# A change to a kernel

A Trainium2 kernel in raw Bass. Each change is traced through the code before it is run; then its result is given, and at the end why.

## The inputs

From the reference program:

~~~python
kernel_name = 'mk_gnn_ffn_d1_gnn_r32_57d9bd'
~~~

The reference program's inputs, by name, type and shape:

~~~text
x: float32 [3125, 256]
src: int32 [53125]
dst: int32 [53125]
edge_type_16: int32 [53125]
edge_weight1: float32 [53125, 1]
L0_gnn_weight: float32 [16, 256, 256]
L0_ffn_Wr: float32 [256, 8]
L0_ffn_br: float32 [8]
L0_ffn_W1: float32 [8, 256, 512]
L0_ffn_b1: float32 [8, 512]
L0_ffn_W2: float32 [8, 512, 256]
L0_ffn_b2: float32 [8, 256]
L0_ffn_gamma: float32 [256]
L0_ffn_beta: float32 [256]
~~~

## The kernel

This version passes the check below. Parts that the changes do not touch are left out, as marked.

~~~python
import numpy as np
import concourse.bass as bass
from concourse import mybir
from contextlib import ExitStack
F32 = mybir.dt.float32
F32R = mybir.dt.float32r
I32 = mybir.dt.int32
U32 = mybir.dt.uint32
ALU = mybir.AluOpType
ACT = mybir.ActivationFunctionType
AX = mybir.AxisListType
P = 128
N_NODES, D = 3125, 256
N_RELS = 16
N_EDGES = 53125
N_EXPERTS, D_FF, TOP_K = 8, 512, 2
LN_EPS = 1e-5
CAPACITY = float(-(-N_NODES * 5 // (4 * N_EXPERTS)))
KH = D // P
NT = -(-N_NODES // P)
LAST = N_NODES - (NT - 1) * P
TROW = N_RELS * D
NCG = TROW // 512
CHUNK = 512
NCH = -(-N_EDGES // CHUNK)
CT = CHUNK // P
TAIL = N_EDGES - (NCH - 1) * CHUNK
SLOTS = 4
WIN = 64
# ... lines 30 to 35 stand in the diff
NQ = TOP_K * NF
NU = NQ // 2
# ... lines 38 to 43 stand in the diff
    table = nc.dram_tensor("table", [NT * P * N_RELS, D], F32, kind="Internal").ap()
    table_tiles = table.rearrange("(t p r) d -> t p (r d)", p=P, r=N_RELS)
    ctx = ExitStack()
    with ctx:
        base = [16512]
        def region(nbytes):
            at = base[0]
# ... lines 51 to 53 left out
        def at(name, shape, dtype, offset):
            return nc.alloc_sbuf_tensor_at(name, shape, dtype, offset=offset)
        def sb(name, shape, dtype=F32):
            return at(name, shape, dtype, region(4 * int(np.prod(shape[1:]))))
        def sem(name):
            return ctx.enter_context(nc.semaphore(name))
        x = sb("x", [P, NT, D])
        acc = sb("acc", [P, KH, ACOLS])
        ident = sb("ident", [P, P])
        minus_half = sb("minus_half", [P, LG])
        eps = sb("eps", [P, LG])
        gamma = sb("gamma", [P, D])
        beta = sb("beta", [P, D])
        wr = sb("wr", [P, KH, N_EXPERTS])
        b1t = sb("b1t", [P, N_EXPERTS * NF])
        b1s = sb("b1s", [P, NQ])
        stat = sb("stat", [P, LG, 6])
# ... lines 71 to 79 stand in the diff
        iota = sb("iota", [P, WIN])
        idx_col = sb("idx_col", [P, NCH, CT], I32)
        norm_col = sb("norm_col", [P, NCH, CT])
        idx_now = sb("idx_now", [P, SLOTS, CT], I32)
        w0_row = sb("w0_row", [1, NCH + 1], I32)
# ... lines 85 to 91 stand in the diff
        r_big = region(65536)
        w_hi = at("w_hi", [P, NCG, KH, 512], F32R, r_big)
        w_lo = at("w_lo", [P, NCG, KH, 512], F32R, r_big + 32768)
        w1_hi = at("w1_hi", [P, TOP_K, KH, D_FF], F32R, r_big)
        w1_lo = at("w1_lo", [P, TOP_K, KH, D_FF], F32R, r_big + 8192)
        w2_hi = at("w2_hi", [P, NQ, D], F32R, r_big + 16384)
# ... lines 98 to 104 stand in the diff
        z = at("z", [P, 2, 2, D], F32, r_cols)
        r_sel = region(4096)
        sel = at("sel", [P, SLOTS, CT, WIN], F32, r_sel)
# ... lines 108 to 110 left out
        t_stage = at("t_stage", [P, 2, TROW], F32, r_stage)
        xl = at("xl", [P, 2 * NG, D], F32, r_stage)
        fb_iota = at("fb_iota", [P, NFB, FBW], F32, r_stage + 1600)
# ... lines 114 to 117 left out
        src_rows = at("src_rows", [NCH, CHUNK], I32, r_gather)
        rel_rows = at("rel_rows", [NCH, CHUNK], I32, r_gather + 2048)
        dst_rows = at("dst_rows", [NCH, CHUNK], I32, r_gather + 4096)
        norm_rows = at("norm_rows", [NCH, CHUNK], F32, r_gather + 6144)
# ... lines 122 to 127 left out
        b1_rows = sb("b1_rows", [N_EXPERTS * NF, P])
        w0_rows = sb("w0_rows", [NCH, 2])
        ones = sb("ones", [P, P])
        mean_sum = sb("mean_sum", [P, KH, NT])
# ... lines 132 to 136 left out
        w_cols = sb("w_cols", [P, TOP_K])
        b2c = sb("b2c", [P, D])
# ... lines 139 to 147 stand in the diff
        x_zeroed, rows_filled, ident_ready = sem("x_zeroed"), sem("rows_filled"), sem("ident_ready")
        pool_step = sem("pool_step")
        consts_ready = sem("consts_ready")
        whi_ready, wlo_even, wlo_odd = sem("whi_ready"), sem("wlo_even"), sem("wlo_odd")
        stat_ready, mv_ready, rstd_ready, xn_ready = sem("stat_ready"), sem("mv_ready"), sem("rstd_ready"), sem("xn_ready")
        tp_ready, hthi_ready, htlo_ready = sem("tp_ready"), sem("hthi_ready"), sem("htlo_ready")
        mm_done, even_out, odd_out = sem("mm_done"), sem("even_out"), sem("odd_out")
        t_written = [sem("t_written0"), sem("t_written1")]
        edge_math, dve_meta, meta_tp, meta_copied = sem("edge_math"), sem("dve_meta"), sem("meta_tp"), sem("meta_copied")
        idx_copied, acc_zeroed = sem("idx_copied"), sem("acc_zeroed")
        idx_now_ready = sem("idx_now_ready")
        gathered = [sem(f"gathered{k}") for k in range(SLOTS)]
        sel_ready, chunk_summed, acc_added = sem("sel_ready"), sem("chunk_summed"), sem("acc_added")
# ... lines 161 to 166 stand in the diff
        mean_ready, logits_ready, route, exp_done = sem("mean_ready"), sem("logits_ready"), sem("route"), sem("exp_done")
        idx_ready = sem("idx_ready")
        w1_got = [sem(f"w1_got{e}") for e in range(TOP_K)]
        w2_got = [sem(f"w2_got{e}") for e in range(TOP_K)]
        b2_got = sem("b2_got")
        wts_ready, wcol_ps, wcol_ready, b2_ps, b2_ready = (
            sem("wts_ready"), sem("wcol_ps"), sem("wcol_ready"), sem("b2_ps"), sem("b2_ready"))
        b1_tp, b1t_ready, b1s_ready = sem("b1_tp"), sem("b1t_ready"), sem("b1s_ready")
# ... lines 175 to 181 left out
        fin_step = sem("fin_step")
        out_written = [sem("out_written0"), sem("out_written1")]
        block = ctx.enter_context(nc.Block())
        def nop_waits(engine):
            engine.nop(nofuse=True)
        def flat(a):
            return a.rearrange("(c e) -> c e", e=CHUNK)
        @block.sync
# ... lines 190 to 201 stand in the diff
            sp.dma_start(x[full:LAST, NT - 1, :], x_in[(NT - 1) * P + full:N_NODES, :]).then_inc(x_in_sem, 16)
            def store_table(t, b):
# ... lines 204 to 213 stand in the diff
                sp.dma_start(w1_raw[:, k, :, :], w1_in.rearrange("e (h p) f -> e p h f", p=P)[e]
                             ).then_inc(w1_got[k], 16)
                sp.dma_start(w2_raw[:, k * NF:(k + 1) * NF, :], w2_in.rearrange("e (j p) d -> e p j d", p=P)[e]
                             ).then_inc(w2_got[k], 16)
                sp.dma_start(b2_pair[0:1, k, :], b2_in[bass.ds(e, 1), :]).then_inc(b2_got, 16)
            def store_out(gi, b, full_group):
                sp.wait_ge(o_ready, gi + 1)
# ... lines 221 to 233 left out
        def _(pool):
            steps = [0]
            def after(ins):
                steps[0] += 1
                ins.then_inc(pool_step, 1)
                pool.wait_ge(pool_step, steps[0])
            nc.gpsimd.memset(x[:, NT - 1, :], 0.0).then_inc(x_zeroed, 1)
            pool.wait_ge(x_zeroed, 1)
            lo = NCH // 32 * 32
# ... lines 243 to 252 left out
            def rstd_pool(var, out_ap, n, half, ready, step_at):
                nc.gpsimd.tensor_tensor(var_eps[:, 0:n], var, eps[:, 0:n], ALU.add).then_inc(pool_step, 1)
                pool.wait_ge(pool_step, step_at)
                nc.gpsimd.tensor_tensor(out_ap, var_eps[:, 0:n], half, ALU.pow).then_inc(ready, 1)
# ... lines 257 to 259 left out
            for c in range(1, NCG, 2):
                pool.wait_ge(w_in_sem[c], 16 * KH)
                pool.wait_ge(whi_ready, c + 1)
                nc.gpsimd.tensor_tensor(w_lo[:, c, :, :], w_raw[:, c, :, :], w_hi[:, c, :, :].bitcast(F32),
                                        ALU.subtract).then_inc(wlo_odd, 1)
            pool.wait_ge(mv_ready, 2)
            pool.wait_ge(rstd_ready, 1)
# ... lines 267 to 272 stand in the diff
            base_steps = steps[0]
            def rstd_tile(t, b):
# ... lines 275 to 283 left out
            nc.gpsimd.memset(acc[:], 0.0).then_inc(acc_zeroed, 1)
            pool.wait_ge(edges_in, 4 * 3 * 16)
            nc.gpsimd.tensor_copy(srcf_rows[:], src_rows[:])
            nc.gpsimd.tensor_copy(relf_rows[:], rel_rows[:])
# ... lines 288 to 294 stand in the diff
                nop_waits(pool)
                for j in range(CT):
# ... lines 297 to 306 left out
            for k in range(SLOTS):
                pool.wait_ge(gathered[k], 64 * (NCH // SLOTS))
            pool.wait_ge(chunk_summed, NCH + SLOTS)
            missed = pool.value_load(w0_row[0:1, NCH:NCH + 1], min_val=0, max_val=1)
            with pool.If(missed):
                with pool.Fori(0, NCH) as c:
                    pool.wait_ge(fb_summed, c * NFB)
                    nc.gpsimd.tensor_copy(idx_now[:, 0, :], idx_col[:, bass.ds(c, 1), :].rearrange("p a b -> p (a b)")
                                          ).then_inc(fb_step, 1)
# ... lines 316 to 340 stand in the diff
                                        ).then_inc(xlb_ready, 1)
            def rstd_out(gi, b, n, step_at):
# ... lines 343 to 345 left out
            def finish(gi, b, n):
# ... lines 347 to 349 left out
                bc = lambda a: a[:].unsqueeze(1).to_broadcast([P, n, D])
                nc.gpsimd.tensor_tensor(ob, zb, bc(gamma), ALU.mult).then_inc(fin_step, 1)
                pool.wait_ge(fin_step, gi * 2 + 1)
# ... lines 353 to 359 stand in the diff
                pool.wait_ge(w2hi_ready, k + 1)
                half = slice(k * NF, k * NF + NF)
                nc.gpsimd.tensor_tensor(w2_lo[:, half, :], w2_raw[:, half, :], w2_hi[:, half, :].bitcast(F32),
                                        ALU.subtract).then_inc(w2lo_ready, 1)
            pool.wait_ge(b2_ready, 1)
            pool.wait_ge(bc_in, 32)
            pool.wait_ge(xl_ready, NT)
            add_b2(0, 2)
            base_steps = steps[0]
# ... lines 369 to 383 left out
            step(12, 0)
            finish(12, 0, 1)
# ... lines 386 to 405 stand in the diff
            def evacuate(t, b, c):
                act.wait_ge(mm_done, t * NCG + (c + 1))
                nc.scalar.activation(t_stage[:, b, c * 512:(c + 1) * 512], bank[c % 4][:], ACT.Copy
                                     ).then_inc(even_out, 1)
            act.wait_ge(w_in_sem[0], 16 * KH)
            nc.scalar.activation(w_hi[:, 0, :, :], w_raw[:, 0, :, :], ACT.Copy).then_inc(whi_ready, 1)
            hi_part(0, 0)
# ... lines 413 to 434 stand in the diff
            act.wait_ge(meta_tp, 1)
            nc.scalar.activation(idx_col[:], tile_cols(5), ACT.Copy).then_inc(idx_copied, 1)
# ... lines 437 to 468 stand in the diff
            act.wait_ge(route, 10)
            nc.scalar.activation(rt[:, 8, :], rt[:, 6, :], ACT.Exp, bias=rt[:, 7, 0:1], accum_out=rt[:, 9, 0:1]
                                 ).then_inc(exp_done, 1)
            act.wait_ge(route, 14)
            nc.scalar.activation(rt[:, 13, 0:TOP_K], rt[:, 11, 0:TOP_K], ACT.Exp, bias=rt[:, 12, 0:1],
                                 accum_out=rt[:, 14, 0:1]).then_inc(exp_done, 1)
            act.wait_ge(idx_ready, 1)
            for k in range(TOP_K):
# ... lines 477 to 483 stand in the diff
            for k in range(TOP_K):
                act.wait_ge(w2s_ready, k + 1)
                half = slice(k * NF, k * NF + NF)
                nc.scalar.activation(w2_hi[:, half, :], w2_raw[:, half, :], ACT.Copy).then_inc(w2hi_ready, 1)
# ... lines 488 to 509 left out
        def _(dve):
# ... lines 511 to 514 left out
            def stats(t, b):
                nc.vector.bn_stats(stat[:, 0, :], x[:, bass.ds(t, 1), :].rearrange("p a d -> p (a d)")
                                   ).then_inc(stat_ready, 1)
                dve.wait_ge(stat_ready, t + 1)
                nop_waits(dve)
                nc.vector.bn_aggr(mv1[:, b, :], stat[:, 0, :]).then_inc(mv_ready, 1)
            def norm(t, b):
                dve.wait_ge(rstd_ready, t + 1)
                dve.wait_ge(tp_ready, t)
                nc.vector.tensor_scalar(xn[:], x[:, bass.ds(t, 1), :].rearrange("p a d -> p (a d)"),
                                        mv1[:, b, 0:1], rstd1[:, bass.ds(t, 1)],
                                        ALU.subtract, ALU.mult).then_inc(xn_ready, 1)
            def lo_part(t, b):
                dve.wait_ge(hthi_ready, t + 1)
                nc.vector.tensor_tensor(ht_lo[:, b, :], bank[4][:, 0:D], ht_hi[:, b, :].bitcast(F32), ALU.subtract
                                        ).then_inc(htlo_ready, 1)
            def evacuate(t, b, c):
                dve.wait_ge(mm_done, t * NCG + (c + 1))
                nc.vector.tensor_copy(t_stage[:, b, c * 512:(c + 1) * 512], bank[c % 4][:]).then_inc(odd_out, 1)
# ... lines 534 to 555 stand in the diff
                evacuate(t, b, 3)
                evacuate(t, b, 5)
# ... lines 558 to 566 stand in the diff
                ins.then_inc(dve_meta, 1)
                dve.wait_ge(dve_meta, meta[0])
            dve.wait_ge(edge_math, 1)
            after(nc.vector.tensor_reduce(w0_rows[:, 0:1], dstf_rows[:], AX.X, ALU.min))
            after(nc.vector.tensor_scalar(pos_rows[:], dstf_rows[:], w0_rows[:, 0:1], None, ALU.subtract))
            after(nc.vector.tensor_scalar(srcf_rows[:], dstf_rows[:], float(NO_NODE // 2), None, ALU.is_lt))
# ... lines 573 to 578 stand in the diff
            dve.wait_ge(meta_tp, 3)
            nc.vector.tensor_copy(rel_pos[:], tile_cols(6)).then_inc(meta_copied, 1)
            dve.wait_ge(meta_tp, 4)
            nc.vector.tensor_copy(dst_col[:], tile_cols(5)).then_inc(meta_copied, 1)
            dve.wait_ge(meta_tp, 5)
            nc.vector.tensor_copy(w0_row[:, 0:NCH], bank[4][0:1, 256:256 + NCH]).then_inc(meta_copied, 1)
            nc.vector.tensor_scalar(w0_row[:, NCH:NCH + 1], bank[4][0:1, 256 + NCH:257 + NCH], 0.5, None, ALU.is_gt
                                    ).then_inc(meta_copied, 1)
# ... lines 587 to 618 stand in the diff
                    dve.wait_ge(fb_added, done)
                    filled += n
                nc.vector.scalar_tensor_tensor(out=fb_norm[:], in0=rel_pos[:], scalar=float(WIN), in1=norm_col[:],
                                               op0=ALU.is_ge, op1=ALU.mult).then_inc(fb_added, 1)
                done += 1
                dve.wait_ge(fb_added, done)
                with dve.Fori(0, NCH) as c:
                    with dve.Fori(0, NFB) as w:
# ... lines 627 to 633 left out
                        for h in range(KH):
                            cols = acc[:, h, bass.ds(w * FBW, FBW)]
# ... lines 636 to 683 stand in the diff
            dve.wait_ge(logits_ready, 1)
            dve.wait_ge(consts_in, 48)
            routed(V.tensor_tensor(rt[:, 0, :], bank[5][0:1, 0:N_EXPERTS], br[:], ALU.add))
# ... lines 687 to 779 left out
            step(12, 0)
            norm_out(12, 0, 1)
        @block.tensor
        def _(pe):
            pe.sem_inc(chunk_summed, SLOTS)
            pe.sem_inc(acc_tp, 2)
            pe.sem_inc(ffn2_done, 2)
            mm = nc.tensor.matmul
            def split_product(out_ap, a_hi, a_lo, b_hi, b_lo, first, last):
                mm(out_ap, a_lo, b_hi, start=first, stop=False)
                mm(out_ap, a_hi, b_lo, start=False, stop=False)
                return mm(out_ap, a_hi, b_hi, start=False, stop=last)
            def transposes(t, ready, src, bank_ap, done):
                pe.wait_ge(ready, t + 1)
                for h in range(KH):
                    last = nc.tensor.transpose(bank_ap[:, h * P:(h + 1) * P], src[:, h * P:(h + 1) * P], ident[:])
                last.then_inc(done, 1)
            def tile_a(t, b, last=False):
                pe.wait_ge(htlo_ready, t + 1)
                for c in range(NCG):
                    if c == NCG // 2 and not last:
                        transposes(t + 1, xn_ready, xn, bank[4], tp_ready)
                    pe.wait_ge(wlo_even if c % 2 == 0 else wlo_odd, c // 2 + 1)
                    pe.wait_ge(even_out if c % 2 == 0 else odd_out, t * (NCG // 2) + (c // 2 + 1))
                    for kh in range(KH):
                        rows = slice(kh * P, (kh + 1) * P)
                        done = split_product(bank[c % 4][:], ht_hi[:, b, rows], ht_lo[:, b, rows],
                                             w_hi[:, c, kh, :], w_lo[:, c, kh, :], kh == 0, kh == KH - 1)
                    done.then_inc(mm_done, 1)
# ... lines 809 to 814 left out
            def to_columns(rows, b, done):
                for j in range(CT):
                    last = nc.tensor.transpose(bank[b][:, j * NCH:(j + 1) * NCH], rows[:, j * P:(j + 1) * P],
                                               ident[0:NCH, 0:NCH])
                last.then_inc(done, 1)
# ... lines 820 to 826 stand in the diff
            pe.wait_ge(consts_ready, 1)
            mm(bank[4][0:1, 256:256 + NCH], w0_rows[:, 0:1], ident[0:NCH, 0:NCH], start=True, stop=True)
            mm(bank[4][0:1, 256 + NCH:257 + NCH], w0_rows[:, 1:2], ones[0:NCH, 0:1], start=True, stop=True
               ).then_inc(meta_tp, 1)
            pe.wait_ge(meta_copied, 5)
# ... lines 832 to 839 stand in the diff
                    for h in range(KH):
                        for j in range(CT):
# ... lines 842 to 849 stand in the diff
                        pe.wait_ge(fb_gathered, c * 64 + 64)
                        pe.wait_ge(fb_sel_ready, c * NFB + w + 1)
                        for h in range(KH):
                            for j in range(CT):
# ... lines 854 to 875 stand in the diff
                last = mm(bank[5][0:1, 0:N_EXPERTS], mean[:, h:h + 1], wr[:, h, :], start=h == 0, stop=h == KH - 1)
            last.then_inc(logits_ready, 1)
            pe.wait_ge(wts_ready, TOP_K)
            mm(bank[5][:, 16:16 + TOP_K], ones[0:1, :], rt[:, 15, 0:TOP_K], start=True, stop=True).then_inc(wcol_ps, 1)
# ... lines 880 to 897 left out
            def ffn2(gi, b, n):
                pe.wait_ge(glo_ready, gi * NU + (NU + 2))
                for s in range(n):
                    pe.wait_ge(z_ready, gi * 2 + (s + 1))
                    for q in range(NQ):
                        rows = slice(s * P, (s + 1) * P)
# ... lines 904 to 933 left out
~~~

## The check

Each version is built for the chip and then run in the instruction-level simulator with its race detector on. The run must end, and the outputs must be finite and agree with the reference within bounds. A version can fail by a data race, a semaphore race, a deadlock, NaN or inf, wrong values, a read of memory that it has not written, or a refusal by the build. The simulator fills memory that was never written with NaN and refuses most reads of bytes that still belong to an earlier tile. The race detector takes semaphore waits and drains, with what follows from them, as order. Queue order serves between TensorE's matmuls and transposes, except in the row-tile case below; on another engine it does not order a compute instruction's write after an earlier compute instruction's read, whatever the distance. It also counts as data races, when nothing orders them, two engines on one PSUM bank and 32-partition quadrant, reads included; two matmuls from different row tiles of one tiling mode into one bank and quadrant; and two Pool instructions in which different Q7 cores both read or both write the same 16 partitions, the cores being counted from each operand's start partition. A wait on an engine's compute instruction covers its earlier compute instructions. Most reads of SBUF or PSUM bytes last written under another tensor's name are refused, padding included.

## Change 1, to the kernel above

~~~diff
--- before.py
+++ after.py
@@ -30,6 +30,8 @@
 NO_NODE = 1 << 20
 FBW = 400
 NFB = -(-NT * P // FBW)
+NIT = NCH // SLOTS
+LAG = 3
 TG = 2 * P
 NG = -(-NT * P // TG)
 NF = D_FF // P
@@ -38,6 +40,7 @@
 ACOLS = NG * TG
 LG = 5
 NLG = NT // LG
+NEWTON = 11
 assert NT % 2 == 1 and NT == NLG * LG and NCH % SLOTS == 0 and NG == 13
 def gnn_ffn(nc, x_in, src_in, dst_in, rel_in, norm_in, w_in, wr_in, br_in, w1_in, b1_in, w2_in, b2_in,
             gamma_in, beta_in, out):
@@ -71,9 +74,10 @@
         mv1 = sb("mv1", [P, 2, 2])
         var_eps = sb("var_eps", [P, LG])
         rstd1 = sb("rstd1", [P, NT])
-        mv2 = sb("mv2", [P, NT, 2])
-        rstd2 = sb("rstd2", [P, NT])
-        mv2_now = sb("mv2_now", [P, LG, 2])
+        mv2 = sb("mv2", [P, 2])
+        root = sb("root", [P, 3])
+        thr_i = sb("thr_i", [NCH, 2], I32)
+        thr = sb("thr", [NCH, 2])
         mv3 = sb("mv3", [P, 2, 2, 2])
         rstd3 = sb("rstd3", [P, 2 * NG])
         iota_i = sb("iota_i", [P, WIN], I32)
@@ -85,7 +89,7 @@
         xn = sb("xn", [P, D])
         ht_hi = sb("ht_hi", [P, 2, D], F32R)
         ht_lo = sb("ht_lo", [P, 2, D], F32R)
-        acc_stage = sb("acc_stage", [P, 3, D])
+        acc_stage = sb("acc_stage", [P, D])
         xs_hi = sb("xs_hi", [P, 2, KH, TG], F32R)
         xs_lo = sb("xs_lo", [P, 2, KH, TG], F32R)
         g = sb("g", [P, 2, 2, TG])
@@ -98,7 +102,6 @@
         w2_lo = at("w2_lo", [P, NQ, D], F32R, r_big + 24576)
         g_hi = at("g_hi", [P, 2, NQ, TG], F32R, r_big + 32768)
         g_lo = at("g_lo", [P, 2, NQ, TG], F32R, r_big + 49152)
-        xn_group = at("xn_group", [P, LG, D], F32, r_big)
         r_cols = region(4096)
         rel_pos = at("rel_pos", [P, NCH, CT], F32, r_cols)
         dst_col = at("dst_col", [P, NCH, CT], F32, r_cols + 1664)
@@ -139,9 +142,7 @@
         br = sb("br", [1, N_EXPERTS])
         pos_rows = at("pos_rows", [NCH, CHUNK], F32, r_gather + 2048)
         miss_rows = at("miss_rows", [NCH, CHUNK], F32, r_gather)
-        RING = [0, 1, 0, 1, 2]
         bank = [ctx.enter_context(nc.psum_tensor(f"bank{i}", [P, 512], F32)) for i in range(8)]
-        ACC_BANKS, XL_BANKS = [bank[0], bank[1], bank[5]], [bank[2], bank[3], bank[6]]
         x0_in, x_in_sem, edges_in, consts_in = sem("x0_in"), sem("x_in"), sem("edges_in"), sem("consts_in")
         bc_in = sem("bc_in")
         w_in_sem = [sem(f"w_in{c}") for c in range(NCG)]
@@ -161,6 +162,8 @@
         fb_step, fb_sel_ready, fb_summed, fb_added, fb_gathered = (
             sem("fb_step"), sem("fb_sel_ready"), sem("fb_summed"), sem("fb_added"), sem("fb_gathered"))
         acc_final = sem("acc_final")
+        newton, xl_read = sem("newton"), sem("xl_read")
+        xn2_ready = sem("xn2_ready")
         staged, acc_tp, x1_ready = sem("staged"), sem("acc_tp"), sem("x1_ready")
         stat2_ready, mv2_ready, rstd2_ready = sem("stat2_ready"), sem("mv2_ready"), sem("rstd2_ready")
         xng_ready, xl_tp, xlt_ready, xl_ready = sem("xng_ready"), sem("xl_tp"), sem("xlt_ready"), sem("xl_ready")
@@ -190,12 +193,15 @@
         def _(sp):
             sp.dma_start(x[:, 0, :], x_in[0:P, :]).then_inc(x0_in, 16)
             for c in range(NCG):
+                if c == NCG // 2:
+                    sp.dma_start(x[:, 1:3, :], x_in[P:3 * P, :].rearrange("(t p) d -> p t d", p=P)).then_inc(x0_in, 16)
                 for kh in range(KH):
                     sp.dma_start(w_raw[:, c, kh, :].rearrange("p (r o) -> p r o", r=2),
                                  w_in[2 * c:2 * c + 2, kh * P:(kh + 1) * P, :].rearrange("r p o -> p r o")
                                  ).then_inc(w_in_sem[c], 16)
-            sp.dma_start(x[:, 1:NT - 1, :],
-                         x_in[P:(NT - 1) * P, :].rearrange("(t p) d -> p t d", p=P)).then_inc(x_in_sem, 16)
+            sp.wait_ge(w_in_sem[NCG - 1], 16 * KH)
+            sp.dma_start(x[:, 3:NT - 1, :],
+                         x_in[3 * P:(NT - 1) * P, :].rearrange("(t p) d -> p t d", p=P)).then_inc(x_in_sem, 16)
             sp.wait_ge(x_zeroed, 1)
             full = LAST // 16 * 16
             sp.dma_start(x[0:full, NT - 1, :], x_in[(NT - 1) * P:(NT - 1) * P + full, :]).then_inc(x_in_sem, 16)
@@ -204,10 +210,16 @@
                 sp.wait_ge(even_out, NCG // 2 * (t + 1) + 2)
                 sp.wait_ge(odd_out, NCG // 2 * (t + 1) + 2)
                 sp.dma_start(table_tiles[t], t_stage[:, b, :]).then_inc(t_written[b], 16)
+            def store_table_in_parts(t, b):
+                for n in range(NCG // 2):
+                    sp.wait_ge(even_out, NCG // 2 * t + n + 3)
+                    sp.wait_ge(odd_out, NCG // 2 * t + n + 3)
+                    part = slice(n * 1024, (n + 1) * 1024)
+                    sp.dma_start(table_tiles[t][:, part], t_stage[:, b, part]).then_inc(t_written[b], 16)
             with sp.Fori(0, NT // 2) as i:
                 for b in range(2):
                     store_table(2 * i + b, b)
-            store_table(NT - 1, 0)
+            store_table_in_parts(NT - 1, 0)
             sp.wait_ge(idx_ready, 1)
             for k in range(TOP_K):
                 e = sp.value_load(top_i[0:1, k:k + 1], min_val=0, max_val=N_EXPERTS - 1)
@@ -267,6 +279,7 @@
             steps[0] += 1
             rstd_pool(mv1[:, 1, 1:2], rstd1[:, 1:2], 1, minus_half[:, 0:1], rstd_ready, steps[0])
             nc.gpsimd.memset(ones[:], 1.0)
+            nc.gpsimd.iota(thr_i[:, 0:1], [[0, 1]], base=0, channel_multiplier=1)
             nc.gpsimd.iota(iota_i[:], [[1, WIN]], base=0, channel_multiplier=0).then_inc(consts_ready, 1)
             pool.wait_ge(consts_ready, 1)
             nc.gpsimd.tensor_copy(iota[:], iota_i[:]).then_inc(consts_ready, 1)
@@ -288,7 +301,7 @@
             after(nc.gpsimd.tensor_copy(dstf_rows[:], dst_rows[:]))
             after(nc.gpsimd.tensor_scalar(idxf_rows[:], srcf_rows[:], float(N_RELS), 0.0, ALU.mult, ALU.add))
             nc.gpsimd.tensor_tensor(idxf_rows[:], idxf_rows[:], relf_rows[:], ALU.add).then_inc(edge_math, 1)
-            pool.wait_ge(t_written[0], 16 * (NT // 2 + 1))
+            pool.wait_ge(t_written[0], 16 * (NT // 2 + NCG // 2))
             pool.wait_ge(t_written[1], 16 * (NT // 2))
             pool.wait_ge(meta_tp, 4)
             def gather(slot, signal):
@@ -316,25 +329,6 @@
                     pool.wait_ge(fb_step, c + 1)
                     gather(0, fb_gathered)
                     pool.wait_ge(fb_gathered, c * 64 + 64)
-            base_steps = steps[0]
-            def rstd_group(gi):
-                pool.wait_ge(mv2_ready, gi + 1)
-                pool.wait_ge(rstd2_ready, gi)
-                rstd_pool(mv2[:, bass.ds(gi * LG, LG), 1], rstd2[:, bass.ds(gi * LG, LG)], LG, minus_half[:],
-                          rstd2_ready, gi + (base_steps + 1))
-            def keep_xl(gi):
-                for j in range(LG):
-                    pool.wait_ge(xng_ready, gi * LG + j + 1)
-                    last = nc.gpsimd.tensor_copy(xl[:, bass.ds(gi * LG + j, 1), :].rearrange("p a b -> p (a b)"),
-                                                 xn_group[:, j, :])
-                    last.then_inc(xl_ready, 1)
-            pool.wait_ge(acc_final, 1)
-            rstd_group(0)
-            with pool.Fori(0, NLG - 1) as gi:
-                rstd_group(gi + 1)
-                keep_xl(gi)
-            keep_xl(NLG - 1)
-            steps[0] = base_steps + NLG
             def add_b2(gi, n):
                 cols = xl[:, bass.ds(gi * 2, n), :]
                 nc.gpsimd.tensor_tensor(cols, cols, b2c[:].unsqueeze(1).to_broadcast([P, n, D]), ALU.add
@@ -353,7 +347,7 @@
                 nc.gpsimd.tensor_tensor(ob, ob, bc(beta), ALU.add).then_inc(fin_step, 1)
                 pool.wait_ge(fin_step, gi * 2 + 2)
                 nc.gpsimd.tensor_tensor(ob, ob, x[:, bass.ds(gi * 2, n), :], ALU.add).then_inc(o_ready, 1)
-            pool.wait_ge(xlt_ready, KH * (NT + 2))
+            pool.wait_ge(xlt_ready, KH * NT)
             nc.gpsimd.tensor_copy(xs_hi[:, 0, :, :], acc[:, :, 0:TG]).then_inc(xshi_ready, 1)
             nc.gpsimd.tensor_copy(xs_hi[:, 1, :, :], acc[:, :, TG:2 * TG]).then_inc(xshi_ready, 1)
             for k in range(TOP_K):
@@ -386,20 +380,7 @@
         @block.scalar
         def _(act):
             act.sem_inc(even_out, 2)
-            act.sem_inc(xlt_ready, 2 * KH)
             act.sem_inc(gelu_done, NU)
-            act.wait_ge(rows_filled, 4)
-            for rows, src in ((src_rows, src_in), (rel_rows, rel_in), (dst_rows, dst_in),
-                              (norm_rows, norm_in.rearrange("e one -> (e one)"))):
-                lo, full = NCH // 32 * 32, NCH - 1
-                act.dma_start(rows[0:lo, :], flat(src[0:lo * CHUNK])).then_inc(edges_in, 16)
-                act.dma_start(rows[lo:full, :], flat(src[lo * CHUNK:full * CHUNK])).then_inc(edges_in, 16)
-                act.dma_start(rows[full:NCH, 0:TAIL], src[full * CHUNK:N_EDGES].unsqueeze(0)).then_inc(edges_in, 16)
-            act.dma_start(b1_rows[:], b1_in.rearrange("e (j p) -> (e j) p", p=P)).then_inc(consts_in, 16)
-            act.dma_start(wr[:], wr_in.rearrange("(h p) e -> p h e", p=P)).then_inc(consts_in, 16)
-            act.dma_start(br[:], br_in.unsqueeze(0)).then_inc(consts_in, 16)
-            act.dma_start(gamma[:], gamma_in.unsqueeze(0).to_broadcast([P, D])).then_inc(bc_in, 16)
-            act.dma_start(beta[:], beta_in.unsqueeze(0).to_broadcast([P, D])).then_inc(bc_in, 16)
             def hi_part(t, b):
                 act.wait_ge(tp_ready, t + 1)
                 nc.scalar.activation(ht_hi[:, b, :], bank[4][:, 0:D], ACT.Copy).then_inc(hthi_ready, 1)
@@ -413,22 +394,34 @@
             for c in range(1, NCG):
                 act.wait_ge(w_in_sem[c], 16 * KH)
                 nc.scalar.activation(w_hi[:, c, :, :], w_raw[:, c, :, :], ACT.Copy).then_inc(whi_ready, 1)
-            act.wait_ge(wlo_even, NCG // 2)
-            act.wait_ge(wlo_odd, NCG // 2)
+                if c in (3, 5, 7):
+                    evacuate(0, 0, c - 3)
+            hi_part(1, 1)
+            evacuate(0, 0, 6)
+            act.wait_ge(rows_filled, 4)
+            for rows, src in ((src_rows, src_in), (rel_rows, rel_in), (dst_rows, dst_in),
+                              (norm_rows, norm_in.rearrange("e one -> (e one)"))):
+                lo, full = NCH // 32 * 32, NCH - 1
+                act.dma_start(rows[0:lo, :], flat(src[0:lo * CHUNK])).then_inc(edges_in, 16)
+                act.dma_start(rows[lo:full, :], flat(src[lo * CHUNK:full * CHUNK])).then_inc(edges_in, 16)
+                act.dma_start(rows[full:NCH, 0:TAIL], src[full * CHUNK:N_EDGES].unsqueeze(0)).then_inc(edges_in, 16)
+            act.dma_start(b1_rows[:], b1_in.rearrange("e (j p) -> (e j) p", p=P)).then_inc(consts_in, 16)
+            act.dma_start(wr[:], wr_in.rearrange("(h p) e -> p h e", p=P)).then_inc(consts_in, 16)
+            act.dma_start(br[:], br_in.unsqueeze(0)).then_inc(consts_in, 16)
+            act.dma_start(gamma[:], gamma_in.unsqueeze(0).to_broadcast([P, D])).then_inc(bc_in, 16)
+            act.dma_start(beta[:], beta_in.unsqueeze(0).to_broadcast([P, D])).then_inc(bc_in, 16)
             def tile_a(t, b, last=False):
-                if isinstance(t, int):
-                    act.wait_ge(t_written[b], 16 * (t // 2))
-                else:
-                    act.wait_ge(t_written[b], t * 8 - 8 * b)
+                act.wait_ge(t_written[b], t * 8 - 8 * b)
                 evacuate(t, b, 0)
                 evacuate(t, b, 2)
                 if not last:
                     hi_part(t + 1, 1 - b)
                 evacuate(t, b, 4)
                 evacuate(t, b, 6)
-            with act.Fori(0, NT // 2) as i:
-                for b in range(2):
-                    tile_a(2 * i + b, b)
+            with act.Fori(0, (NT - 3) // 2) as i:
+                tile_a(2 * i + 1, 1)
+                tile_a(2 * i + 2, 0)
+            tile_a(NT - 2, 1)
             tile_a(NT - 1, 0, last=True)
             def tile_cols(b):
                 return bank[b][:, 0:CT * NCH].rearrange("p (j c) -> p c j", j=CT)
@@ -437,32 +430,46 @@
             act.wait_ge(meta_tp, 2)
             nc.scalar.activation(norm_col[:], tile_cols(7), ACT.Copy).then_inc(meta_copied, 1)
             act.wait_ge(idx_copied, 1)
-            with act.Fori(0, NCH // SLOTS) as i:
+            def place_indices(i):
                 for k in range(SLOTS):
                     act.wait_ge(gathered[k], i * 64)
                     nc.scalar.activation(idx_now[:, k, :], idx_col[:, bass.ds(i * SLOTS + k, 1), :].rearrange(
                         "p a b -> p (a b)"), ACT.Copy).then_inc(idx_now_ready, 1)
+            def stage(t):
+                act.wait_ge(acc_tp, t)
+                nc.scalar.activation(acc_stage[:].rearrange("p (h n) -> p h n", h=KH),
+                                     acc[:, :, bass.ds(t * P, P)], ACT.Copy).then_inc(staged, 1)
+            def keep(t):
+                act.wait_ge(xn2_ready, t + 1)
+                nc.scalar.activation(xl[:, bass.ds(t, 1), :].rearrange("p a d -> p (a d)"), xn[:], ACT.Copy
+                                     ).then_inc(xl_ready, 1)
+                act.wait_ge(xl_tp, t + 1)
+                for h in range(KH):
+                    nc.scalar.activation(acc[:, h, bass.ds(t * P, P)], bank[3][:, h * P:(h + 1) * P], ACT.Copy,
+                                         accum_out=mean_sum[:, h, bass.ds(t, 1)]).then_inc(xlt_ready, 1)
+            act.wait_ge(meta_copied, 5)
+            general = act.value_load(w0_row[0:1, NCH:NCH + 1], min_val=0, max_val=1)
+            with act.If(general):
+                with act.Fori(0, NIT) as i:
+                    place_indices(i)
+                act.wait_ge(acc_final, 1)
+                with act.Fori(0, NT) as t:
+                    stage(t)
+                    keep(t)
+            with act.Else():
+                with act.Fori(0, LAG) as i:
+                    place_indices(i)
+                with act.Fori(0, NIT - LAG) as t:
+                    place_indices(t + LAG)
+                    act.wait_ge(acc_added, t * SLOTS + (LAG * SLOTS + 2))
+                    stage(t)
+                    keep(t)
+                act.wait_ge(acc_added, NCH + 2)
+                for t in range(NIT - LAG, NT):
+                    stage(t)
+                    keep(t)
             act.wait_ge(b1_tp, 1)
             nc.scalar.activation(b1t[:], bank[4][:, 0:N_EXPERTS * NF], ACT.Copy).then_inc(b1t_ready, 1)
-            def stage(t, s):
-                act.wait_ge(acc_tp, t + 1)
-                nc.scalar.activation(acc_stage[:, s, :].rearrange("p (h n) -> p h n", h=KH),
-                                     acc[:, :, bass.ds(t * P, P)], ACT.Copy).then_inc(staged, 1)
-            def transposed(t, j):
-                act.wait_ge(xl_tp, t + 1)
-                for h in range(KH):
-                    nc.scalar.activation(acc[:, h, bass.ds(t * P, P)], XL_BANKS[RING[j]][:, h * P:(h + 1) * P], ACT.Copy,
-                                         accum_out=mean_sum[:, h, bass.ds(t, 1)]).then_inc(xlt_ready, 1)
-            act.wait_ge(acc_final, 1)
-            for j in range(LG):
-                stage(j, RING[j])
-            with act.Fori(0, NLG - 1) as gi:
-                for j in range(LG):
-                    stage(gi * LG + (LG + j), RING[j])
-                for j in range(LG):
-                    transposed(gi * LG + j, j)
-            for j in range(LG):
-                transposed((NLG - 1) * LG + j, j)
             act.wait_ge(route, 3)
             nc.scalar.activation(rt[:, 2, :], rt[:, 0, :], ACT.Exp, bias=rt[:, 1, 0:1], accum_out=rt[:, 3, 0:1]
                                  ).then_inc(exp_done, 1)
@@ -477,7 +484,6 @@
                 e = act.value_load(top_i[0:1, k:k + 1], min_val=0, max_val=N_EXPERTS - 1)
                 nc.scalar.activation(b1s[:, k * NF:(k + 1) * NF], b1t[:, bass.ds(e * NF, NF)], ACT.Copy
                                      ).then_inc(b1s_ready, 1)
-            act.wait_ge(xl_ready, NT)
             for k in range(TOP_K):
                 act.wait_ge(w1_got[k], 16)
                 nc.scalar.activation(w1_hi[:, k, :, :], w1_raw[:, k, :, :], ACT.Copy).then_inc(w1hi_ready, 1)
@@ -534,22 +540,29 @@
             dve.wait_ge(x0_in, 16)
             stats(0, 0)
             norm(0, 0)
-            for n, c in enumerate(range(0, NCG, 2)):
+            def w_low(c):
                 dve.wait_ge(w_in_sem[c], 16 * KH)
                 dve.wait_ge(whi_ready, c + 1)
                 nc.vector.tensor_tensor(w_lo[:, c, :, :], w_raw[:, c, :, :], w_hi[:, c, :, :].bitcast(F32),
                                         ALU.subtract).then_inc(wlo_even, 1)
-                if n == 0:
-                    lo_part(0, 0)
+            w_low(0)
+            lo_part(0, 0)
+            w_low(2)
+            w_low(4)
+            evacuate(0, 0, 1)
+            w_low(6)
+            dve.wait_ge(x0_in, 32)
+            stats(1, 1)
+            evacuate(0, 0, 3)
+            norm(1, 1)
+            evacuate(0, 0, 5)
+            lo_part(1, 1)
+            evacuate(0, 0, 7)
             dve.wait_ge(x_in_sem, 48)
-            dve.wait_ge(wlo_odd, NCG // 2)
             def tile_a(t, b, last=False):
                 if not last:
                     stats(t + 1, 1 - b)
-                if isinstance(t, int):
-                    dve.wait_ge(t_written[b], 16 * (t // 2))
-                else:
-                    dve.wait_ge(t_written[b], t * 8 - 8 * b)
+                dve.wait_ge(t_written[b], t * 8 - 8 * b)
                 evacuate(t, b, 1)
                 if not last:
                     norm(t + 1, 1 - b)
@@ -558,9 +571,10 @@
                 if not last:
                     lo_part(t + 1, 1 - b)
                 evacuate(t, b, 7)
-            with dve.Fori(0, NT // 2) as i:
-                for b in range(2):
-                    tile_a(2 * i + b, b)
+            with dve.Fori(0, (NT - 3) // 2) as i:
+                tile_a(2 * i + 1, 1)
+                tile_a(2 * i + 2, 0)
+            tile_a(NT - 2, 1)
             meta = [0]
             def after(ins):
                 meta[0] += 1
@@ -573,6 +587,13 @@
             after(nc.vector.scalar_tensor_tensor(out=miss_rows[:], in0=pos_rows[:], scalar=float(WIN),
                                                  in1=srcf_rows[:], op0=ALU.is_ge, op1=ALU.mult))
             after(nc.vector.tensor_reduce(w0_rows[:, 1:2], miss_rows[:], AX.X, ALU.max))
+            dve.wait_ge(consts_ready, 1)
+            after(nc.vector.tensor_scalar(thr_i[:, 1:2], thr_i[:, 0:1], SLOTS.bit_length() - 1, None,
+                                          ALU.arith_shift_right))
+            after(nc.vector.tensor_scalar(thr[:, 0:1], thr_i[:, 1:2], float(P), float(P * (1 - LAG)), ALU.mult,
+                                          ALU.add))
+            after(nc.vector.tensor_tensor(thr[:, 1:2], w0_rows[:, 0:1], thr[:, 0:1], ALU.is_lt))
+            after(nc.vector.tensor_tensor(w0_rows[:, 1:2], w0_rows[:, 1:2], thr[:, 1:2], ALU.max))
             tile_a(NT - 1, 0, last=True)
             def tile_cols(b):
                 return bank[b][:, 0:CT * NCH].rearrange("p (j c) -> p c j", j=CT)
@@ -587,32 +608,66 @@
             dve.wait_ge(meta_copied, 5)
             dve.wait_ge(consts_ready, 2)
             dve.wait_ge(acc_zeroed, 1)
-            with dve.Fori(0, NCH // SLOTS) as i:
+            def weigh(i):
                 for k in range(SLOTS):
                     c = bass.ds(i * SLOTS + k, 1)
                     for j in range(CT):
                         last = nc.vector.tensor_scalar(sel[:, k, j, :], iota[:], rel_pos[:, c, j], norm_col[:, c, j],
                                                        ALU.is_equal, ALU.mult)
                     last.then_inc(sel_ready, 1)
+            def add_chunk(i, k):
+                w0 = dve.value_load(w0_row[0:1, bass.ds(i * SLOTS + k, 1)], min_val=0, max_val=N_NODES - 1)
+                dve.wait_ge(chunk_summed, i * SLOTS + (SLOTS + k + 1))
+                dve.wait_ge(acc_added, i * SLOTS + (k + 2))
+                window = acc[:, :, bass.ds(w0, WIN)]
+                nc.vector.tensor_tensor(window, window, bank[6 + k % 2][:, 0:KH * WIN].rearrange(
+                    "p (h w) -> p h w", h=KH), ALU.add).then_inc(acc_added, 1)
+            def chunks(i):
+                weigh(i)
                 for k in range(SLOTS):
-                    w0 = dve.value_load(w0_row[0:1, bass.ds(i * SLOTS + k, 1)], min_val=0, max_val=N_NODES - 1)
-                    dve.wait_ge(chunk_summed, i * SLOTS + (SLOTS + k + 1))
-                    dve.wait_ge(acc_added, i * SLOTS + (k + 2))
-                    window = acc[:, :, bass.ds(w0, WIN)]
-                    nc.vector.tensor_tensor(window, window, bank[6 + k % 2][:, 0:KH * WIN].rearrange(
-                        "p (h w) -> p h w", h=KH), ALU.add).then_inc(acc_added, 1)
-            dve.wait_ge(acc_added, NCH + 2)
-            missed = dve.value_load(w0_row[0:1, NCH:NCH + 1], min_val=0, max_val=1)
-            with dve.If(missed):
-                dve.wait_ge(t_written[0], 16 * (NT // 2 + 1))
+                    add_chunk(i, k)
+            def add_messages(t):
+                dve.wait_ge(acc_tp, t + 1)
+                tile = x[:, bass.ds(t, 1), :].rearrange("p a d -> p (a d)")
+                nc.vector.tensor_tensor(tile, tile, bank[5][:, 0:D], ALU.add).then_inc(x1_ready, 1)
+                dve.wait_ge(x1_ready, t + 1)
+                nop_waits(dve)
+                nc.vector.bn_stats(stat[:, 0, :], tile).then_inc(stat2_ready, 1)
+                dve.wait_ge(stat2_ready, t * 2 + 1)
+                nop_waits(dve)
+                nc.vector.bn_aggr(mv2[:], stat[:, 0, :]).then_inc(stat2_ready, 1)
+            def normalise(t):
+                dve.wait_ge(stat2_ready, t * 2 + 2)
+                n = [0]
+                def then(ins):
+                    n[0] += 1
+                    ins.then_inc(newton, 1)
+                    dve.wait_ge(newton, t * NEWTON + n[0])
+                ve, y, m = root[:, 0:1], root[:, 1:2], root[:, 2:3]
+                then(nc.vector.tensor_scalar(ve, mv2[:, 1:2], LN_EPS, None, ALU.add))
+                then(nc.vector.tensor_scalar(y.bitcast(I32), ve.bitcast(I32), -0.5, 1597463007.0, ALU.mult, ALU.add))
+                for _ in range(3):
+                    then(nc.vector.tensor_tensor(m, y, y, ALU.mult))
+                    then(nc.vector.scalar_tensor_tensor(out=m, in0=m, scalar=-0.5, in1=ve, op0=ALU.mult, op1=ALU.mult))
+                    then(nc.vector.scalar_tensor_tensor(out=y, in0=m, scalar=1.5, in1=y, op0=ALU.add, op1=ALU.mult))
+                assert n[0] == NEWTON
+                dve.wait_ge(xl_tp, t)
+                dve.wait_ge(xl_ready, t)
+                nc.vector.tensor_scalar(xn[:], x[:, bass.ds(t, 1), :].rearrange("p a d -> p (a d)"),
+                                        mv2[:, 0:1], y, ALU.subtract, ALU.mult).then_inc(xn2_ready, 1)
+            general = dve.value_load(w0_row[0:1, NCH:NCH + 1], min_val=0, max_val=1)
+            with dve.If(general):
+                with dve.Fori(0, NIT) as i:
+                    chunks(i)
+                dve.wait_ge(acc_added, NCH + 2)
+                dve.wait_ge(t_written[0], 16 * (NT // 2 + NCG // 2))
                 dve.wait_ge(t_written[1], 16 * (NT // 2))
-                nc.vector.tensor_copy(fb_iota[:, 0, 0:WIN], iota[:]).then_inc(fb_added, 1)
-                done = 1
+                line = fb_iota[:].rearrange("p a b -> p (a b)")
+                nc.vector.tensor_copy(line[:, 0:WIN], iota[:]).then_inc(fb_added, 1)
+                done, filled = 1, WIN
                 dve.wait_ge(fb_added, done)
-                filled = WIN
                 while filled < NFB * FBW:
                     n = min(filled, NFB * FBW - filled)
-                    line = fb_iota[:].rearrange("p a b -> p (a b)")
                     nc.vector.tensor_scalar(line[:, filled:filled + n], line[:, 0:n], float(filled), None, ALU.add
                                             ).then_inc(fb_added, 1)
                     done += 1
@@ -636,48 +691,30 @@
                             nc.vector.tensor_tensor(cols, cols, bank[6 + h][:, 0:FBW], ALU.add
                                                     ).then_inc(fb_added, 1)
                         dve.wait_ge(fb_added, s * KH + (done + KH))
-            dve.drain().then_inc(acc_final, 1)
-            def add_messages(t, j):
-                dve.wait_ge(acc_tp, t + 1 + 2)
-                tile = x[:, bass.ds(t, 1), :].rearrange("p a d -> p (a d)")
-                nc.vector.tensor_tensor(tile, tile, ACC_BANKS[RING[j]][:, 0:D], ALU.add).then_inc(x1_ready, 1)
-                dve.wait_ge(x1_ready, t + 1)
-                nop_waits(dve)
-                nc.vector.bn_stats(stat[:, j, :], tile).then_inc(stat2_ready, 1)
-            def aggregate(gi):
-                dve.wait_ge(stat2_ready, gi * (2 * LG) + LG)
-                nop_waits(dve)
-                for j in range(LG):
-                    nc.vector.bn_aggr(mv2_now[:, j, :], stat[:, j, :]).then_inc(stat2_ready, 1)
-                dve.wait_ge(stat2_ready, gi * (2 * LG) + 2 * LG)
-                nc.vector.tensor_copy(mv2[:, bass.ds(gi * LG, LG), :], mv2_now[:]).then_inc(mv2_ready, 1)
-            def normalise(gi):
-                dve.wait_ge(rstd2_ready, gi + 1)
-                for j in range(LG):
-                    t = gi * LG + j
-                    nc.vector.tensor_scalar(xn_group[:, j, :], x[:, bass.ds(t, 1), :].rearrange("p a d -> p (a d)"),
-                                            mv2[:, bass.ds(t, 1), 0], rstd2[:, bass.ds(t, 1)],
-                                            ALU.subtract, ALU.mult).then_inc(xng_ready, 1)
-            def normalise_loop(gi):
-                dve.wait_ge(xl_ready, gi * LG)
-                dve.wait_ge(xl_tp, gi * LG)
-                normalise(gi)
-            for j in range(LG):
-                add_messages(j, j)
-            aggregate(0)
-            with dve.Fori(0, NLG - 1) as gi:
-                for j in range(LG):
-                    add_messages(gi * LG + (LG + j), j)
-                aggregate(gi + 1)
-                normalise_loop(gi)
-            normalise_loop(NLG - 1)
+                dve.drain().then_inc(acc_final, 1)
+                with dve.Fori(0, NT) as t:
+                    add_messages(t)
+                    normalise(t)
+            with dve.Else():
+                with dve.Fori(0, LAG) as i:
+                    chunks(i)
+                with dve.Fori(0, NIT - LAG) as t:
+                    weigh(t + LAG)
+                    add_messages(t)
+                    add_chunk(t + LAG, 0)
+                    normalise(t)
+                    for k in range(1, SLOTS):
+                        add_chunk(t + LAG, k)
+                for t in range(NIT - LAG, NT):
+                    add_messages(t)
+                    normalise(t)
             n_route = [0]
             def routed(ins):
                 n_route[0] += 1
                 ins.then_inc(route, 1)
                 dve.wait_ge(route, n_route[0])
             V = nc.vector
-            dve.wait_ge(xlt_ready, KH * (NT + 2))
+            dve.wait_ge(xlt_ready, KH * NT)
             V.tensor_reduce(mean[:], mean_sum[:], AX.X, ALU.add).then_inc(mean_ready, 1)
             dve.wait_ge(mean_ready, 1)
             V.tensor_scalar(mean[:], mean[:], 1.0 / N_NODES, None, ALU.mult).then_inc(mean_ready, 1)
@@ -820,7 +857,7 @@
             pe.wait_ge(edge_math, 1)
             to_columns(idxf_rows, 5, meta_tp)
             to_columns(norm_rows, 7, meta_tp)
-            pe.wait_ge(dve_meta, 5)
+            pe.wait_ge(dve_meta, 9)
             to_columns(pos_rows, 6, meta_tp)
             pe.wait_ge(idx_copied, 1)
             to_columns(dstf_rows, 5, meta_tp)
@@ -832,8 +869,8 @@
             pe.wait_ge(consts_in, 48)
             nc.tensor.transpose(bank[4][:, 0:N_EXPERTS * NF], b1_rows[:],
                                 ident[0:N_EXPERTS * NF, 0:N_EXPERTS * NF]).then_inc(b1_tp, 1)
-            with pe.Fori(0, NCH // SLOTS) as i:
-                for k in range(SLOTS):
+            def sum_chunks(i, ks):
+                for k in ks:
                     pe.wait_ge(sel_ready, i * SLOTS + (k + 1))
                     pe.wait_ge(acc_added, i * SLOTS + (k + 1))
                     pe.wait_ge(gathered[k], i * 64 + 64)
@@ -842,8 +879,16 @@
                             last = mm(bank[6 + k % 2][:, h * WIN:(h + 1) * WIN], gath[:, k, j, h * P:(h + 1) * P],
                                       sel[:, k, j, :], start=j == 0, stop=j == CT - 1)
                     last.then_inc(chunk_summed, 1)
-            missed = pe.value_load(w0_row[0:1, NCH:NCH + 1], min_val=0, max_val=1)
-            with pe.If(missed):
+            def acc_tile(t):
+                pe.wait_ge(x1_ready, t)
+                transposes(t, staged, acc_stage, bank[5], acc_tp)
+            def xl_tile(t):
+                pe.wait_ge(xlt_ready, t * KH)
+                transposes(t, xn2_ready, xn, bank[3], xl_tp)
+            general = pe.value_load(w0_row[0:1, NCH:NCH + 1], min_val=0, max_val=1)
+            with pe.If(general):
+                with pe.Fori(0, NIT) as i:
+                    sum_chunks(i, range(SLOTS))
                 pe.wait_ge(acc_added, NCH + 2)
                 with pe.Fori(0, NCH) as c:
                     with pe.Fori(0, NFB) as w:
@@ -854,22 +899,22 @@
                                 last = mm(bank[6 + h][:, 0:FBW], gath[:, 0, j, h * P:(h + 1) * P], fb_sel[:, j, :],
                                           start=j == 0, stop=j == CT - 1)
                         last.then_inc(fb_summed, 1)
-            def acc_tile(t, j):
-                if not isinstance(t, int) or t >= 2:
-                    pe.wait_ge(x1_ready, t - 1)
-                transposes(t, staged, acc_stage[:, RING[j], :], ACC_BANKS[RING[j]], acc_tp)
-            def xl_tile(t, j):
-                pe.wait_ge(xlt_ready, t * KH + KH)
-                transposes(t, xng_ready, xn_group[:, j, :], XL_BANKS[RING[j]], xl_tp)
-            for j in range(LG):
-                acc_tile(j, j)
-            with pe.Fori(0, NLG - 1) as gi:
-                for j in range(LG):
-                    acc_tile(gi * LG + (LG + j), j)
-                for j in range(LG):
-                    xl_tile(gi * LG + j, j)
-            for j in range(LG):
-                xl_tile((NLG - 1) * LG + j, j)
+                with pe.Fori(0, NT) as t:
+                    acc_tile(t)
+                    xl_tile(t)
+            with pe.Else():
+                with pe.Fori(0, LAG) as i:
+                    sum_chunks(i, range(SLOTS))
+                with pe.Fori(0, NIT - LAG) as t:
+                    sum_chunks(t + LAG, (0,))
+                    acc_tile(t)
+                    sum_chunks(t + LAG, (1,))
+                    sum_chunks(t + LAG, (2,))
+                    xl_tile(t)
+                    sum_chunks(t + LAG, (3,))
+                for t in range(NIT - LAG, NT):
+                    acc_tile(t)
+                    xl_tile(t)
             pe.wait_ge(mean_ready, 2)
             pe.wait_ge(b1t_ready, 1)
             for h in range(KH):
~~~

### Trace

1. Diff, in order.
 - Constants: NIT, LAG=3, NEWTON=11.
 - Buffers: `mv2` becomes [P,2]; `root`, `thr_i`, `thr` are added; `acc_stage` becomes a single buffer; `xn_group`, `mv2_now`, `rstd2` and the bank rings go.
 - Semaphores: `newton`, `xl_read`, `xn2_ready` are added.
 - SP: x tiles 1-2 load early on `x0_in`, the rest on `x_in_sem`; the last table tile is stored in four parts.
 - Pool: iota into `thr_i`; the table wait becomes 16*(12+4); group rstd and `keep_xl` are removed; the `xlt_ready` wait becomes KH*NT.
 - ACT: the `xlt_ready` pre-increment goes; tile 0 is interleaved; `place_indices`, `stage`, `keep` run under If/Else; the `xl_ready` wait is dropped.
 - DVE: tile 0 interleaved; threshold math; `weigh`, `add_chunk`, `add_messages`, `normalise`.
 - PE: `dve_meta` wait 9; `sum_chunks`, `acc_tile` on bank 5, `xl_tile` on bank 3.

2. Numbers. NT=25, LAST=53, NCH=104, NIT=26, NIT-LAG=23, KH=2, NCG=8. The fast path runs t=0..22 in the loop and 23, 24 as the tail, so 25 tiles and 26 iterations are covered.

3. Early x load. DVE waits `x0_in` at 16 and later at 32, and SP issues both DMAs with no wait between them. Can the 16 be met by a mixture? The Trainium skill's page on DMA says two DMAs in flight sharing one semaphore can fill each other's count, and that completion is not FIFO per issuing engine. So `dve.wait_ge(x0_in, 16)` does not strictly prove tile 0 landed. The first DMA has eight weight DMAs in front of the second, so it usually lands first. This stays a possible fault, dependent on how completion is modelled.

4. Tile 0 for deadlock. ACT converts chunks 0..3, then evacuates c=0 (`mm_done`≥1). PE c=0 needs `htlo_ready` 1 and `wlo_even` 1, both available. ACT c=5 evacuates 2, needing `mm_done` 3, which needs w_low(2) (`whi_ready` 3). DVE w_low(6) needs `whi_ready` 7, issued before ACT's c=7. Pool's odd loop needs `whi_ready` 8, which precedes evacuate(0,0,4). Then DVE stats(1,1) gives `mv_ready` 2, Pool gives `rstd_ready` 2, norm(1,1) gives `xn_ready` 2, PE transposes at c=4, and `mm_done` 5 releases ACT. hi_part(1,1) needs `tp_ready` 2 and lo_part(1,1) needs `hthi_ready` 2. No cycle.

5. Table parts. For t=24, n=0 waits for 99 on both out semaphores; n=3 waits for 102 = 2+100. `t_written[0]` totals 16*12+16*4=256, matching the Pool wait. The intermediate wait at 192 is passed by both engines before any part is issued. Closed.

6. Threshold. `thr` = (c>>2)*128-256. Tile t is staged after iterations up to t+2; iteration i=t+3 must start at (t+1)*128 = i*128-256. Equality is allowed, matching `is_lt`. Tile t and later windows are disjoint. `dve_meta` increments are five old and four new, so 9 is right. `thr_i[:,0:1]` is written by Pool before the iota that raises `consts_ready`, which DVE waits for. Closed.

7. Newton. The three operations times three plus two make 11. The int guess is rounded in fp32, an error far below the guess's own; three iterations then converge. Padded rows have variance 0 plus 1e-5, finite. Each step waits on the previous one.

8. `acc_tp`. The tensor block still begins with `pe.sem_inc(acc_tp, 2)`; no hunk touches that line. The old code used the offset: `dve.wait_ge(acc_tp, t + 1 + 2)` and `act.wait_ge(acc_tp, t + 1)` for the two-tile reuse. The new waits are `dve.wait_ge(acc_tp, t + 1)` and `act.wait_ge(acc_tp, t)`. Is the offset of 2 still accounted for?
 - t=0: DVE needs 1 and the semaphore holds 2 before any transpose. The wait is open.
 - t=1: needs 2, also open with no tile transposed.
 - t=12: needs 13; the value is 13 once 11 transposes (tiles 0..10) are done, two short of tile 12's own.
 - t=24: needs 25, reached after 23 tiles.
 So DVE is never held for tile t's transpose.

9. Does another wait order that read? On the fast path DVE has run chunks(0..2) and weigh(3), then reads `bank[5][:, 0:D]` in `add_messages(0)`. PE writes bank 5 in `acc_tile(0)` after `staged` 1 and `x1_ready` 0. `staged` 1 comes from ACT after `acc_added` 14, which is DVE's twelfth chunk add. DVE waits on neither `staged` nor anything after it; its last chunk wait was `chunk_summed`, raised by PE before this transpose. PE's `x1_ready` wait at t=0 is for 0 and gives no reverse order. The bank's earlier `dst_col` contents may be what DVE reads. TensorE's write and VectorE's read of bank 5, all quadrants, are thus unordered. The PSUM page of the Trainium skill calls that a collision on the same bank and quadrant.

10. General path. After `acc_final`, `add_messages(0)` again needs only `acc_tp` 1 while ACT stages and PE transposes. The same pair is unordered whichever branch runs.

11. ACT side. `stage(t)` rewrites `acc_stage`; keep(t-1) waited `xl_tp` t, and PE does xl_tile(t-1) after acc_tile(t-1), so that reuse is ordered in spite of the loose wait.

12. Others. `xn` is protected by `xl_tp` and `xl_ready`. xl overlays t_stage, whose stores precede the gathers and so `chunk_summed`. Dropping ACT's `xl_ready` wait before `w1_hi` goes with the removed `xn_group`. Bank 3's xl use follows `meta_copied` 5, after DVE's last evacuation of c=7; bank 3 reads are ordered by `xlt_ready`.

13. Weighing. The `acc_tp` fault exists on every schedule and both branches: DVE's bank 5 read is unordered with PE's transpose. It would also give wrong sums, but the detector should report the access pair. The shared `x0_in` could be reported as a semaphore race earlier, which is less certain. The forecast is a data race on bank 5.

Verdict before the run: it fails with a data race (chance of passing: 4 in 100).

### Result

The version failed with a semaphore race.

~~~text
SemaphoreRace: SP (I-138) increments semaphore 100:x0_in from 16 to 32 and is not ordered after DVE (I-1313)'s wait for it >= 16, which can be met by SP (I-129) (incremented it to 16) and also by this update: on hardware the wait may pass after either.
~~~

## Trying a fix

Step 3 found it: I-129 loads tile 0, I-138 loads `x[:, 1:3, :]`, and both raise `x0_in` under I-1313's wait for 16. The early load needs its own semaphore, which keeps it unblocked. Steps 8 to 10 found a second fault, cured by dropping `pe.sem_inc(acc_tp, 2)`.

~~~diff
--- before.py
+++ after.py
@@ -163,5 +163,5 @@
             sem("fb_step"), sem("fb_sel_ready"), sem("fb_summed"), sem("fb_added"), sem("fb_gathered"))
         acc_final = sem("acc_final")
-        newton, xl_read = sem("newton"), sem("xl_read")
+        newton, x12_in = sem("newton"), sem("x12_in")
         xn2_ready = sem("xn2_ready")
         staged, acc_tp, x1_ready = sem("staged"), sem("acc_tp"), sem("x1_ready")
@@ -195,5 +195,5 @@
             for c in range(NCG):
                 if c == NCG // 2:
-                    sp.dma_start(x[:, 1:3, :], x_in[P:3 * P, :].rearrange("(t p) d -> p t d", p=P)).then_inc(x0_in, 16)
+                    sp.dma_start(x[:, 1:3, :], x_in[P:3 * P, :].rearrange("(t p) d -> p t d", p=P)).then_inc(x12_in, 16)
                 for kh in range(KH):
                     sp.dma_start(w_raw[:, c, kh, :].rearrange("p (r o) -> p r o", r=2),
@@ -552,5 +552,5 @@
             evacuate(0, 0, 1)
             w_low(6)
-            dve.wait_ge(x0_in, 32)
+            dve.wait_ge(x12_in, 16)
             stats(1, 1)
             evacuate(0, 0, 3)
@@ -820,5 +820,4 @@
         def _(pe):
             pe.sem_inc(chunk_summed, SLOTS)
-            pe.sem_inc(acc_tp, 2)
             pe.sem_inc(ffn2_done, 2)
             mm = nc.tensor.matmul
~~~

Each x semaphore now counts one early DMA. The new name replaces the unused `xl_read`, so the semaphore total stays the same. Without the initial 2, `acc_tp` reaches t + 1 only after tile t's transpose, which orders the bank 5 read, and `stage(t)` waits for t finished transposes. PE needs only `x1_ready` t and `staged` t + 1 there, so no cycle appears. The remaining risk is a hidden fault in the new interleaving or the Newton arithmetic. Chance of passing: 77 in 100.

The patched version passed the check.

The run confirms both mends together. It shows neither alone, and the patched version was not run on a chip. The patch cures both faults and gives up no overlap that a correct order allows; a wait on SP for `x0_in` before the second DMA would also serve, but would hold SP's later loads. "Each x semaphore now counts one early DMA" fits only `x0_in` and `x12_in`: `x_in_sem` counts three later ones.

## Why change 1 failed

A wait for at least 16 is safe from a later increment only when that increment is ordered after the wait, or after the increments that the wait counted. SP's second DMA on `x0_in` was ordered after neither. Before the change one DMA used `x0_in`, and the later x loads used `x_in_sem`, waited for at its full 48.

The second fault has its own rule: a count raised in advance opens each later wait early by that amount. Before the change, DVE's `dve.wait_ge(acc_tp, t + 1 + 2)` added the 2 back, and ACT's `act.wait_ge(acc_tp, t + 1)` used it for the reuse of the ring. The new waits dropped the offset and left the initial 2 in place.

A chip could be harmed by the first fault. The Trainium skill's DMA page says that engine completions of two DMAs in flight can together fill a shared count before the first has landed, so `bn_stats` could read stale parts of tile 0. How often that would happen is not run.

The trace in hindsight. Step 3 had the reported fault: the 16 "does not strictly prove tile 0 landed". It then set it aside because the first DMA "usually lands first", and step 13 called it "less certain". That was the false step. Likely timing orders nothing, and by the DMA page cited there the completions of two DMAs in flight are not in issue order as a whole. The printed SP lines show no wait between the two DMAs, so the ambiguity holds on every schedule. It also sits at DVE's wait for tile 0, long before `add_messages`, so it should have ranked first.

Steps 8 to 10 hold, though the message does not mention their fault. The patched version removes `pe.sem_inc(acc_tp, 2)`, so it lacks that fault. A version with only the `x0_in` repair was not run, so failure there by a data race is likely but unshown.

To carry over. When a change puts a further DMA on an existing semaphore, look at each wait that does not count the new increment. If that increment is ordered neither after the wait nor after the increments that the wait counted, it is a semaphore race, whichever DMA probably lands first.
